# A change to a kernel

A Trainium2 kernel in raw Bass. Each change is traced through the code before it is run; then its result is given, and at the end why.

## The inputs

From the reference program:

~~~python
kernel_name = 'mk_adj_ffn_d1_adj_r2_86e5a4'
~~~

The reference program's inputs, by name, type and shape:

~~~text
x: float32 [512, 128]
adj: int32 [512, 512]
L0_gnn_h_neigh: float32 [512, 128]
L0_gnn_Wq: float32 [128, 128]
L0_gnn_bq: float32 [128]
L0_gnn_Wk: float32 [128, 128]
L0_gnn_bk: float32 [128]
L0_gnn_Wv: float32 [128, 128]
L0_gnn_bv: float32 [128]
L0_gnn_Wo: float32 [128, 128]
L0_gnn_bo: float32 [128]
L0_gnn_E: float32 [2, 128]
L0_ffn_Wr: float32 [128, 8]
L0_ffn_br: float32 [8]
L0_ffn_ln_g: float32 [8, 128]
L0_ffn_ln_b: float32 [8, 128]
L0_ffn_W1: float32 [8, 128, 512]
L0_ffn_b1: float32 [8, 512]
L0_ffn_W2: float32 [8, 512, 128]
L0_ffn_b2: float32 [8, 128]
~~~

## The kernel

This version passes the check below. Parts that the changes do not touch are left out, as marked.

~~~python
from contextlib import ExitStack
import concourse.bass as bass
from concourse import mybir
ALU = mybir.AluOpType
ACT = mybir.ActivationFunctionType
F32 = mybir.dt.float32
F32R = mybir.dt.float32r
BF16 = mybir.dt.bfloat16
I32 = mybir.dt.int32
U32 = mybir.dt.uint32
P = 128
EPS = 1e-5
MASKED = -1e9
LOWEST_MAX = -1e8
TINY = 1e-30
HEAD_ROWS = 32
PARTS = 2
def gnn_ffn_kernel(nc, x, adj, h_neigh, Wq, bq, Wk, bk, Wv, bv, Wo, bo, E, Wr, br, ln_g, ln_b, W1, b1, W2, b2, out):
    T, D = x.shape
    N = h_neigh.shape[0]
    NE, _, F = W1.shape
    NT, NI, FC = T // P, N // P, F // P
    DH = 16
    H = D // DH
    G = 4
    NG = H // G
    HT = 2
    NHALF = NT // HT
    TOK = HT * P
    NU = NHALF * NG
# ... lines 31 to 37 stand in the diff
    LEAD = NS_U + 6
    NP_RING = 2 * G
    NXE_RING = 3
    NH_RING = 8
    HALF_E = NE * FC
    C_E1, C_BK, C_BQ, NEARLY = 0, 1, 2, 3
    C_B1, C_G, C_B = NEARLY, NEARLY + NE * FC, NEARLY + NE * FC + NE
    NROWS = NE * FC + 2 * NE
    with ExitStack() as ctx:
        def sb(name, shape, dt):
            return ctx.enter_context(nc.sbuf_tensor(name, shape, dt))
        def sem(name):
            return ctx.enter_context(nc.semaphore(name))
        bank = [ctx.enter_context(nc.psum_tensor(f"bank{i}", [P, 512], F32)) for i in range(8)]
        S_BANK, X_BANK, O_BANK, MISC = [0, 1], [2, 3, 4], [5, 6], 7
        x_sb = sb("x_sb", [P, NT, D], F32)
# ... lines 54 to 56 left out
        wo_sb = sb("wo_sb", [P, D], F32)
        row_e1 = sb("row_e1", [1, D], F32)
        rows_qk = sb("rows_qk", [2, D], F32)
        rows = sb("rows", [NROWS, D], F32)
# ... lines 61 to 67 left out
        ident = sb("ident", [P, P], F32)
        identb = sb("identb", [P, P], BF16)
        pick_q = sb("pick_q", [P, PARTS, H, MAXROW], F32R)
        pick_k = sb("pick_k", [P, PARTS, H, MAXROW], F32R)
        warm = sb("warm", [P, 512], BF16)
        scrap = sb("scrap", [P, 1], F32)
        half_pow = sb("half_pow", [P, NT], F32)
        euler = sb("euler", [P, HT], F32)
        expert_no = sb("expert_no", [P, NE], F32)
# ... lines 77 to 80 left out
        xn1 = sb("xn1", [P, NT, D], F32)
        xb = sb("xb", [P, NT, D], F32)
        xn1T = sb("xn1T", [P, T], F32)
# ... lines 84 to 90 stand in the diff
        KA = sb("KA", [KROWS, H, N], F32R)
        Va = sb("Va", [P, NI, H, HEAD_ROWS], F32)
        maskb = sb("maskb", [P, NT, N], BF16)
        maskT = sb("maskT", [P, NI, T], BF16)
# ... lines 95 to 102 stand in the diff
        rden = sb("rden", [P, NU, HT * G], F32)
        o_nat = sb("o_nat", [P, NHALF, HT, H, DH], F32)
        o_natT = sb("o_natT", [P, NHALF, TOK], F32)
        x2 = sb("x2", [P, NT, D], F32)
        stats2 = sb("stats2", [P, NT, 6], F32)
        mv2 = sb("mv2", [P, NT, 2], F32)
        vw = sb("vw", [P, NT, 2], F32)
        rvw = sb("rvw", [P, NT, 2], F32)
        sw = sb("sw", [P, NT], F32)
        sdb = sb("sdb", [P, NT], F32)
        xn2 = sb("xn2", [P, NT, D], F32)
        xn2T = sb("xn2T", [P, NHALF, TOK], F32)
        logits = sb("logits", [P, NT, NE], F32)
# ... lines 116 to 122 left out
        wfirst = sb("wfirst", [P, NT, NE], F32)
        wsecond = sb("wsecond", [P, NT, NE], F32)
        wexp = sb("wexp", [P, NT, NE], F32)
# ... lines 126 to 132 stand in the diff
        in_hn, in_wo, in_rows, in_bc, in_adj = (sem(n) for n in ("in_hn", "in_wo", "in_rows", "in_bc", "in_adj"))
        in_x = [sem(f"in_x_{half}") for half in range(NHALF)]
        in_e1, in_bias_rows, in_wk, in_wq, in_wv = (sem(n) for n in ("in_e1", "in_bias_rows", "in_wk", "in_wq", "in_wv"))
        e1_ready, cols_early_ready, early_done = sem("e1_ready"), sem("cols_early_ready"), sem("early_done")
        wq_done, wk_done, wv_done, wqT_ready, wkT_ready, wvT_ready, khi_ready = (
            sem(n) for n in ("wq_done", "wk_done", "wv_done", "wqT_ready", "wkT_ready", "wvT_ready", "khi_ready"))
        va_const_ready, expert_no_ready, warm_ready, half_pow_ready = (
            sem(n) for n in ("va_const_ready", "expert_no_ready", "warm_ready", "half_pow_ready"))
        in_adj2, in_bc2 = sem("in_adj2"), sem("in_bc2")
        in_small, in_w1, in_w2 = sem("in_small"), [sem(f"in_w1_{e}") for e in range(NE)], [sem(f"in_w2_{e}") for e in range(NE)]
        ident_ready, pick_zero, pick_ready, const_ready, pool_step = sem("ident_ready"), sem("pick_zero"), sem("pick_ready"), sem("const_ready"), sem("pool_step")
        dve_step, act_step = sem("dve_step"), sem("act_step")
# ... lines 145 to 152 stand in the diff
        picked, heads_ready = sem("picked"), sem("heads_ready")
        s_done, s_used = sem("s_done"), sem("s_used")
        nmax_ready, nmaxT_done, nmaxT_ready, nmax_in = sem("nmax_ready"), sem("nmaxT_done"), sem("nmaxT_ready"), sem("nmax_in")
        st_done, exp_done, pv_done, o_ready = sem("st_done"), sem("exp_done"), sem("pv_done"), sem("o_ready")
        oT_done, onat_ready, onatT_done, onatT_ready, proj_done, x2_ready = (
            sem(n) for n in ("oT_done", "onat_ready", "onatT_done", "onatT_ready", "proj_done", "x2_ready"))
        vw_ready, rvw_ready, xn2_ready, xn2T_done, xn2T_ready = (
            sem(n) for n in ("vw_ready", "rvw_ready", "xn2_ready", "xn2T_done", "xn2T_ready"))
        logits_done, gap_ready, egap_ready, wexp_ready, wexpT_done, wexpT_ready, b2_done, acc0_ready, logits_used = (
            sem(n) for n in ("logits_done", "gap_ready", "egap_ready", "wexp_ready", "wexpT_done", "wexpT_ready", "b2_done", "acc0_ready", "logits_used"))
        oT_used = sem("oT_used")
# ... lines 164 to 171 stand in the diff
        def tile_of(r):
            return r // 2 % HT, 2 * (r // (2 * HT)) + r % 2
        @block.sync
        def _(sp):
            sp.dma_start(x_sb[:, 0:HT, :], x[0:TOK, :].rearrange("(t p) d -> p t d", p=P)).then_inc(in_x[0], 16)
            sp.dma_start(w_sb[:, 1, :], Wk).then_inc(in_wk, 16)
            sp.dma_start(rows_qk[0:1, :], bk.rearrange("(a d) -> a d", a=1)).then_inc(in_bias_rows, 16)
            sp.dma_start(rows_qk[1:2, :], bq.rearrange("(a d) -> a d", a=1)).then_inc(in_bias_rows, 16)
            sp.dma_start(adj_sb[:, 0:HT, :], adj[0:TOK, :].rearrange("(t p) n -> p t n", p=P)).then_inc(in_adj, 16)
            sp.dma_start(w_sb[:, 2, :], Wv).then_inc(in_wv, 16)
            sp.dma_start(adj_sb[:, HT:NT, :], adj[TOK:T, :].rearrange("(t p) n -> p t n", p=P)).then_inc(in_adj2, 16)
            sp.dma_start(bv_bc[:], bv.partition_broadcast(P)).then_inc(in_bc, 16)
            sp.dma_start(wo_sb[:], Wo).then_inc(in_wo, 16)
            sp.dma_start(rows[0:NE * FC, :], b1.rearrange("e (c p) -> (e c) p", p=P)).then_inc(in_rows, 16)
            sp.dma_start(rows[NE * FC:NE * FC + NE, :], ln_g).then_inc(in_rows, 16)
# ... lines 187 to 197 stand in the diff
                sp.wait_ge(y_used, NE * (half + 1))
                sp.dma_start(out[half * TOK:(half + 1) * TOK, :].rearrange("(t p) d -> p t d", p=P),
                             acc[:, (NE - 1) % 2, half * HT:(half + 1) * HT, :]).then_inc(stored, 16)
            sp.wait_ge(stored, 16 * NHALF)
        @block.gpsimd
        def _(pool):
            steps = [0]
            def step(ins):
                steps[0] += 1
                ins.then_inc(pool_step, 1)
                pool.wait_ge(pool_step, steps[0])
            pool.dma_start(row_e1[:], E[1:2, :]).then_inc(in_e1, 16)
            step(pool.memset(ident[:], 0.0))
            pool.affine_select(out=ident[:], in_=ident[:], compare_op=ALU.not_equal, fill=1.0, base=0,
                               pattern=[[-1, P]], channel_multiplier=1).then_inc(ident_ready, 1)
            pool.memset(half_pow[:], -0.5)
# ... lines 214 to 217 left out
            def first_rstd(half):
                pool.wait_ge(const_ready, rest[0])
                pool.wait_ge(var1_ready, half + 1)
                pool.tensor_tensor(rstd[:, half * HT:(half + 1) * HT], var_eps[:, half * HT:(half + 1) * HT],
                                   half_pow[:, 0:HT], ALU.pow).then_inc(rstd1_ready, 1)
# ... lines 223 to 235 left out
            pool.memset(Va[:, :, :, DH:DH + 1], 1.0).then_inc(va_const_ready, 1)
# ... lines 237 to 240 left out
            for t in range(HT, NT):
                pool.tensor_scalar(maskb[:, t, :], adj_sb[:, t, :], 0.0, MASKED, ALU.is_equal, ALU.mult).then_inc(maskb2_ready, 1)
            pool.iota(expert_no[:], pattern=[[1, NE]], base=0, channel_multiplier=0,
# ... lines 244 to 249 left out
            for t in range(NT):
                last = pool.tensor_tensor(xb[:, t, :], x_sb[:, t, :], bo_bc[:], ALU.add)
            last.then_inc(xb_ready, 1)
            def w1_rest(e):
                pool.wait_ge(w1hi_ready, e + 1)
                pool.tensor_tensor(w1_part[:, e, 1, :], w1_sb[:, e, :], w1_part[:, e, 0, :].bitcast(F32),
                                   ALU.subtract).then_inc(w1part_ready, 1)
            for e in range(NE // 2):
                w1_rest(e)
# ... lines 259 to 266 stand in the diff
                    for e in range(NE // 2, NE):
# ... lines 268 to 274 stand in the diff
            pe.wait_ge(warm_ready, 1)
            keep_warm(WARM0)
            pe.wait_ge(ident_ready, 1)
            pe.wait_ge(in_hn, 16)
            for i in range(NI):
                last = pe.transpose(bank[2][:, i * P:(i + 1) * P], hn_sb[:, i, :], ident[:])
            last.then_inc(hT_done, 1)
            pe.wait_ge(in_e1, 16)
            pe.transpose(bank[MISC][:, C_E1:C_E1 + 1], row_e1[:], ident[0:1, 0:1]).then_inc(early_done, 1)
            pe.wait_ge(in_wk, 16)
            pe.transpose(bank[1][:, P:2 * P], w_sb[:, 1, :], ident[:]).then_inc(wk_done, 1)
            pe.wait_ge(in_wq, 16)
            pe.transpose(bank[6][:, 0:P], w_sb[:, 0, :], ident[:]).then_inc(wq_done, 1)
            def transpose_xn1(half):
                pe.wait_ge(xn1_ready, half + 1)
                if half == 1:
                    pe.wait_ge(msgT_ready, 1)
# ... lines 292 to 294 left out
            def project_q(half):
                pe.wait_ge(xn1T_ready, half + 1)
                pe.wait_ge(wqT_ready, 1)
                b = bank[(3, 6)[half]][:, half * TOK:(half + 1) * TOK]
                pe.matmul(b, wT[:, 0, :], xn1T[:, half * TOK:(half + 1) * TOK], start=True, stop=True).then_inc(q_done, 1)
            def transpose_wv():
                pe.wait_ge(in_wv, 16)
                pe.wait_ge(wqT_ready, 1)
                pe.transpose(bank[6][:, 0:P], w_sb[:, 2, :], ident[:]).then_inc(wv_done, 1)
            def project_v():
                pe.wait_ge(wvT_ready, 1)
                for i in range(NI):
                    last = pe.matmul(bank[5][:, i * P:(i + 1) * P], msgT[:, i * P:(i + 1) * P], wT[:, 2, :], start=True, stop=True)
                last.then_inc(v_done, 1)
# ... lines 309 to 311 left out
            pe.transpose(bank[MISC][:, C_BK:C_BQ + 1], rows_qk[:], ident[0:2, 0:2]).then_inc(early_done, 1)
            pe.wait_ge(wkT_ready, 1)
            pe.wait_ge(msgT_ready, 1)
            pe.matmul(bank[4][:], wT[:, 1, :], msgT[:], start=True, stop=True).then_inc(k_done, 1)
# ... lines 316 to 323 stand in the diff
                at = slice(0, N) if what == 0 else slice(half * TOK, (half + 1) * TOK)
# ... lines 325 to 341 stand in the diff
                t, j = tile_of(r)
                t += half * HT
                if n == NS_U:
                    pe.wait_ge(const_ready, 4)
                if n == NG * NS_U:
                    pe.wait_ge(const_ready, 5)
# ... lines 348 to 366 stand in the diff
            def transposed_scores(n):
                u, r = n // NX_U, n % NX_U
# ... lines 369 to 375 stand in the diff
                    pe.wait_ge(maskT_ready, half + 1)
                if n >= len(X_BANK):
                    pe.wait_ge(exp_done, n - len(X_BANK) + 1)
                b = bank[X_BANK[n % len(X_BANK)]]
                pe.matmul(b[:], identb[:], maskT[:, 2 * ip:2 * ip + 2, half * TOK:(half + 1) * TOK], start=True, stop=False)
                for k in range(2):
                    i = 2 * ip + k
                    last = pe.matmul(b[:, k * TOK:(k + 1) * TOK], KA[:, head, i * P:(i + 1) * P],
                                     QA[:, head, half * TOK:(half + 1) * TOK], start=False, stop=(k == 1))
                last.then_inc(st_done, 1)
            def weighted_values(q):
                u, ip = q // NIP, q % NIP
                half, g = unit[u]
# ... lines 389 to 392 left out
                pe.wait_ge(exp_done, G * (q + 1))
# ... lines 394 to 400 left out
            def transpose_output(u):
                pe.wait_ge(o_ready, u + 1)
                misc_free()
                for t in range(HT):
                    last = pe.transpose(bank[MISC][:, t * P:(t + 1) * P], O_sb[:, u, t * P:(t + 1) * P], ident[:])
                last.then_inc(oT_done, 1)
                misc_uses.append((onat_ready, u + 1))
            def transpose_normalised(half):
                misc_free()
                for t in range(HT):
                    last = pe.transpose(bank[MISC][:, t * P:(t + 1) * P],
                                        o_nat[:, half, t, :, :].rearrange("p h d -> p (h d)"), ident[:])
                last.then_inc(onatT_done, 1)
                misc_uses.append((onatT_ready, half + 1))
            def project(half):
                misc_free()
                for t in range(HT):
                    last = pe.matmul(bank[MISC][:, t * P:(t + 1) * P], o_natT[:, half, t * P:(t + 1) * P], wT[:, 3, :],
                                     start=True, stop=True)
                last.then_inc(proj_done, 1)
                misc_uses.append((x2_ready, half + 1))
            def transpose_xn2(half):
                pe.wait_ge(xn2_ready, half + 1)
                misc_free()
                for t in range(HT):
                    last = pe.transpose(bank[MISC][:, t * P:(t + 1) * P], xn2[:, half * HT + t, :], ident[:])
                last.then_inc(xn2T_done, 1)
                misc_uses.append((xn2T_ready, half + 1))
            def route(half):
                pe.wait_ge(in_small, 32)
                misc_free()
                for t in range(HT):
                    last = pe.matmul(bank[MISC][:, t * NE:(t + 1) * NE], xn2T[:, half, t * P:(t + 1) * P], wr_sb[:],
                                     start=True, stop=True)
                last.then_inc(logits_done, 1)
                misc_uses.append((logits_used, half + 1))
            def transpose_weights(half):
                pe.wait_ge(wexp_ready, half + 1)
                misc_free()
                for t in range(HT):
                    last = pe.transpose(bank[MISC][0:NE, t * P:(t + 1) * P], wexp[:, half * HT + t, :], ident[:])
                last.then_inc(wexpT_done, 1)
                misc_uses.append((wexpT_ready, half + 1))
            def output_bias(half):
                misc_free()
                for t in range(HT):
                    last = pe.matmul(bank[MISC][:, t * P:(t + 1) * P], wexpT[:, half, t * P:(t + 1) * P], b2_sb[:],
                                     start=True, stop=True)
                last.then_inc(b2_done, 1)
                misc_uses.append((acc0_ready, half + 1))
            def hidden(n):
# ... lines 452 to 455 left out
                if n < len(X_BANK):
                    pe.wait_ge(exp_done, NU * NX_U - len(X_BANK) + n + 1)
# ... lines 458 to 464 left out
            def expert_out(n):
                e, c, m = n % HALF_E // FC, n % FC, n // FC
                if n < FC:
                    pe.wait_ge(s_used, NU * NS_U)
# ... lines 469 to 478 left out
            def transpose_masks(half):
                pe.wait_ge(ident_ready, 2)
                if half == 0:
                    pe.wait_ge(maskb_ready, HT)
                else:
                    pe.wait_ge(maskb2_ready, HT)
                misc_free()
                b = bank[MISC][:].bitcast(BF16)
                for i in range(NI):
                    for k in range(HT):
                        last = pe.transpose(b[:, i * TOK + k * P:i * TOK + (k + 1) * P],
                                            maskb[:, half * HT + k, i * P:(i + 1) * P], identb[:])
                last.then_inc(mT_done, 1)
# ... lines 492 to 545 stand in the diff
                if n >= FC:
                    expert_out(n - FC)
                if n in tail:
                    tail[n]()
        @block.scalar
        def _(act):
# ... lines 552 to 554 left out
            act.dma_start(x_sb[:, HT:NT, :], x[TOK:T, :].rearrange("(t p) d -> p t d", p=P)).then_inc(in_x[1], 16)
            act.wait_ge(warm_ready, 1)
            act.activation(scrap[:], warm[:, 0:1], ACT.Exp)
            act.wait_ge(early_done, 1)
            act.activation(cols[:, C_E1:C_E1 + 1], bank[MISC][:, C_E1:C_E1 + 1], ACT.Copy).then_inc(e1_ready, 1)
            act.wait_ge(e1_ready, 1)
# ... lines 561 to 598 stand in the diff
                    act.wait_ge(pv_done, n // G - 1)
                act.activation(PT[:, n % NP_RING, :], bank[X_BANK[n % len(X_BANK)]][:], ACT.Exp).then_inc(exp_done, 1)
            def output(u):
                act.wait_ge(pv_done, NIP * (u + 1))
                act.activation(O_sb[:, u, :], bank[O_BANK[u % 2]][:, 0:TOK], ACT.Copy).then_inc(o_ready, 1)
            def w1_rounded(e):
                act.wait_ge(in_w1[e], 16)
                act.activation(w1_part[:, e, 0, :], w1_sb[:, e, :], ACT.Copy).then_inc(w1hi_ready, 1)
            def from_misc(done, dst, ready, half, rows_=P):
                act.wait_ge(done, half + 1)
                act.activation(dst, bank[MISC][0:rows_, 0:TOK], ACT.Copy).then_inc(ready, 1)
# ... lines 610 to 629 stand in the diff
                act.activation(hid[:, n % NH_RING, :], bank[X_BANK[(NU * NX_U + n) % len(X_BANK)]][:, 0:TOK], ACT.Gelu,
# ... lines 631 to 643 stand in the diff
            steps = [0]
            def step(ins):
                steps[0] += 1
                ins.then_inc(dve_step, 1)
                dve.wait_ge(dve_step, steps[0])
            def first_norm(half):
                ts = range(half * HT, (half + 1) * HT)
                dve.wait_ge(in_x[half], 16)
                for t in ts:
                    last = dve.bn_stats(stats[:, t, :], x_sb[:, t, :])
                step(last)
                for t in ts:
                    last = dve.bn_aggr(mv[:, t, :], stats[:, t, :])
                step(last)
                dve.tensor_scalar(var_eps[:, half * HT:(half + 1) * HT], mv[:, half * HT:(half + 1) * HT, 1], EPS, None,
                                  ALU.add).then_inc(var1_ready, 1)
            def first_norm_b(half):
                dve.wait_ge(rstd1_ready, half + 1)
                for t in range(half * HT, (half + 1) * HT):
                    last = dve.tensor_scalar(xn1[:, t, :], x_sb[:, t, :], mv[:, t, 0:1], rstd[:, t:t + 1], ALU.subtract, ALU.mult)
                last.then_inc(xn1_ready, 1)
# ... lines 665 to 674 stand in the diff
            first_norm(0)
            dve.wait_ge(pick_zero, 2)
            dve.wait_ge(ident_ready, 1)
            head_rows = ident[:].rearrange("p (h d) -> p h d", d=DH).unsqueeze(2).broadcast_to([P, H, 2, DH])
            for part in range(PARTS):
                q_cols = pick_q[:, part, :, :].rearrange("p h (c r d) -> p h c r d", c=2, d=DH)[:, :, part, :, :]
                k_cols = pick_k[:, part, :, :].rearrange("p h (r c d) -> p h r c d", c=2, d=DH)[:, :, :, part, :]
                dve.tensor_copy(q_cols, head_rows).then_inc(pick_ready, 1)
                dve.tensor_copy(k_cols, head_rows).then_inc(pick_ready, 1)
            first_norm_b(0)
# ... lines 685 to 699 stand in the diff
            first_norm_b(1)
            def values():
# ... lines 702 to 704 left out
                for i in range(NI):
                    last = dve.tensor_tensor(Va[:, i, :, 0:DH], bank[5][:, i * P:(i + 1) * P].rearrange("p (h d) -> p h d", d=DH),
                                             bv_bc[:].rearrange("p (h d) -> p h d", d=DH), ALU.add)
                last.then_inc(va_ready, 1)
            def maximum(n):
                u, r = n // NS_U, n % NS_U
# ... lines 711 to 713 left out
                if n == NG * NS_U:
                    dve.wait_ge(maskb2_ready, HT)
                dve.wait_ge(s_done, n + 1)
# ... lines 717 to 729 stand in the diff
                o = bank[MISC][:, 0:TOK].rearrange("p (t j r) -> p t j r", t=HT, j=G)
                d = den[:, u, :].rearrange("p (t j) -> p t j", j=G)
                step(dve.tensor_scalar(d, o[:, :, :, DH], TINY, None, ALU.max))
                step(dve.reciprocal(rden[:, u, :], den[:, u, :]))
                for t in range(HT):
                    r = rden[:, u, t * G:(t + 1) * G].unsqueeze(2).broadcast_to([P, G, DH])
                    last = dve.tensor_tensor(o_nat[:, half, t, G * g:G * g + G, :], o[:, t, :, 0:DH], r, ALU.mult)
                last.then_inc(onat_ready, 1)
            def second_norms(half):
                ts = slice(half * HT, (half + 1) * HT)
                dve.wait_ge(proj_done, half + 1)
                dve.wait_ge(xb_ready, 1)
                dve.tensor_tensor(x2[:, ts, :], bank[MISC][:, 0:TOK].rearrange("p (t d) -> p t d", d=D), xb[:, ts, :],
                                  ALU.add).then_inc(x2_ready, 1)
# ... lines 744 to 746 left out
                step(last)
                for t in range(half * HT, (half + 1) * HT):
                    last = dve.bn_aggr(mv2[:, t, :], stats2[:, t, :])
                step(last)
                dve.tensor_scalar(vw[:, ts, 0], mv2[:, ts, 1], EPS, None, ALU.add)
# ... lines 752 to 762 stand in the diff
                dve.wait_ge(in_bc2, 32)
                dve.wait_ge(logits_done, half + 1)
                for t in tiles:
                    k = t - half * HT
                    last = dve.scalar_tensor_tensor(out=logits[:, t, :], in0=bank[MISC][:, k * NE:(k + 1) * NE],
                                                    scalar=sdb[:, t:t + 1], in1=br_bc[:], op0=ALU.mult, op1=ALU.add)
# ... lines 769 to 772 left out
                step(last)
                dve.tensor_tensor(gap[:, ts], top[:, ts, 1], top[:, ts, 0], ALU.subtract).then_inc(gap_ready, 1)
                for t in tiles:
                    last = dve.max_index(top_at[:, t, :], top[:, t, :], logits[:, t, :])
                step(last)
                dve.tensor_copy(top_no[:, ts, :], top_at[:, ts, 0:2])
            def router_b(half):
                ts, tiles = slice(half * HT, (half + 1) * HT), range(half * HT, (half + 1) * HT)
# ... lines 781 to 789 left out
                dve.tensor_tensor(wexp[:, ts, :], wfirst[:, ts, :], wsecond[:, ts, :], ALU.add).then_inc(wexp_ready, 1)
            def start_sum(half):
                ts = slice(half * HT, (half + 1) * HT)
                dve.wait_ge(b2_done, half + 1)
                dve.tensor_tensor(acc[:, 1, ts, :], bank[MISC][:, 0:TOK].rearrange("p (t d) -> p t d", d=D), x2[:, ts, :],
                                  ALU.add).then_inc(acc0_ready, 1)
                dve.wait_ge(acc0_ready, half + 1)
            def expert_in(m):
                half, e = m // NE, m % NE
                if e == 0:
                    dve.wait_ge(cols_ready, 1)
# ... lines 801 to 804 left out
                step(dve.tensor_scalar(xe[:, z, :], xn2T[:, half, :], cols[:, C_G + e:C_G + e + 1], cols[:, C_B + e:C_B + e + 1],
                                       ALU.mult, ALU.add))
                step(dve.tensor_copy(xe_part[:, z, 0, :], xe[:, z, :]))
                dve.tensor_tensor(xe_part[:, z, 1, :], xe[:, z, :], xe_part[:, z, 0, :].bitcast(F32), ALU.subtract).then_inc(xe_ready, 1)
            def add_expert(m):
                half, e = m // NE, m % NE
# ... lines 811 to 813 left out
                for k in range(HT):
                    t = half * HT + k
                    last = dve.scalar_tensor_tensor(out=acc[:, e % 2, t, :], in0=bank[S_BANK[m % 2]][:, k * P:(k + 1) * P],
                                                    scalar=wexp[:, t, e:e + 1], in1=acc[:, 1 - e % 2, t, :],
                                                    op0=ALU.mult, op1=ALU.add)
                last.then_inc(y_used, 1)
# ... lines 820 to 829 stand in the diff
                    normalise(0)
            normalise(1)
# ... lines 832 to 841 left out
            for m in range(NHALF * NE):
                if m + NXE_RING < NHALF * NE:
# ... lines 844 to 848 left out
                    second_norms_b(1)
                if m == 3:
# ... lines 851 to 857 stand in the diff
        'L0_ffn_b1', 'L0_ffn_W2', 'L0_ffn_b2']
_OUTS = [((512, 128), 'float32')]
def kernel(**inputs):
# ... lines 861 to 866 left out
    for name in _INS:
        a = _np.ascontiguousarray(inputs[name])
        arrays[f"in_{name}_dram"] = a
        args.append(nc.dram_tensor(f"in_{name}_dram", a.shape, _mybir.dt.from_np(a.dtype), kind="ExternalInput").ap())
    for i, (shape, dtype) in enumerate(_OUTS):
        dt = _mybir.dt.from_np(_np.dtype(dtype))
        args.append(nc.dram_tensor(f"out_{i}_dram", shape, dt, kind="ExternalOutput").ap())
# ... lines 874 to 877 left out
~~~

## The check

Each version is built for the chip and then run in the instruction-level simulator with its race detector on. The run must end, and the outputs must be finite and agree with the reference within bounds. A version can fail by a data race, a semaphore race, a deadlock, NaN or inf, wrong values, a read of memory that it has not written, or a refusal by the build. The simulator fills memory that was never written with NaN and refuses most reads of bytes that still belong to an earlier tile.

## Change 1, to the kernel above

~~~diff
--- before.py
+++ after.py
@@ -31,7 +31,7 @@
     KROWS = 96
     MAXROW = 4 * DH
     WARM0, WARM1, WARM2, WARM3, WARM4, WARM5 = 7, 3, 1, 5, 3, 3
-    assert D == P and N == 512 and T == 512 and H == 8
+    assert NE == 2 * NU and D == P and N == 512 and T == 512 and H == 8
     NS_U = HT * G
     NIP = NI // 2
     NX_U = NIP * G
@@ -84,7 +84,6 @@
         wT = sb("wT", [P, 4, D], F32)
         cols = sb("cols", [P, NEARLY + NROWS], F32)
         msgT = sb("msgT", [P, N], F32)
-        q_full = sb("q_full", [P, TOK], F32)
         q_part = sb("q_part", [P, PARTS, T], F32R)
         k_part = sb("k_part", [P, PARTS, N], F32R)
         QA = sb("QA", [KROWS, H, T], F32R)
@@ -95,8 +94,8 @@
         junk = sb("junk", [P, 2, N], BF16)
         mx = sb("mx", [P, NU, NS_U], F32)
         nmax = sb("nmax", [P, NU, NS_U], F32)
-        nmax_part = sb("nmax_part", [P, NU, HT, PARTS, G], F32R)
-        nmaxT = sb("nmaxT", [PARTS * G, NU, TOK], F32)
+        nmax_part = sb("nmax_part", [P, NU + 1, HT, PARTS * G], F32R)
+        nmaxT = sb("nmaxT", [PARTS * G, NU + 1, TOK], F32)
         PT = sb("PT", [P, NP_RING, 512], F32)
         O_sb = sb("O_sb", [P, NU, TOK], F32)
         den = sb("den", [P, NU, HT * G], F32)
@@ -126,7 +125,6 @@
         wexpT = sb("wexpT", [NE, NHALF, TOK], F32)
         w1_part = sb("w1_part", [P, NE, PARTS, F], F32R)
         xe = sb("xe", [P, NXE_RING, TOK], F32)
-        k_full = xe[:, 0:N // TOK, :].rearrange("p a n -> p (a n)")
         xe_part = sb("xe_part", [P, NXE_RING, PARTS, TOK], F32R)
         hid = PT[:, :, 0:TOK]
         acc = sb("acc", [P, 2, NT, D], F32)
@@ -145,8 +143,8 @@
         var1_ready, rstd1_ready, xn1_ready, xn1T_ready = sem("var1_ready"), sem("rstd1_ready"), sem("xn1_ready"), sem("xn1T_ready")
         xT_done, w_done, hT_done, rows_done, wo_done, q_done, k_done, v_done, mT_done = (
             sem(n) for n in ("xT_done", "w_done", "hT_done", "rows_done", "wo_done", "q_done", "k_done", "v_done", "mT_done"))
-        wT_ready, cols_ready, msgT_ready, kfull_ready, qpart_ready, kpart_ready = (
-            sem(n) for n in ("wT_ready", "cols_ready", "msgT_ready", "kfull_ready", "qpart_ready", "kpart_ready"))
+        wT_ready, cols_ready, msgT_ready, qpart_ready, kpart_ready = (
+            sem(n) for n in ("wT_ready", "cols_ready", "msgT_ready", "qpart_ready", "kpart_ready"))
         va_ready, maskb_ready, maskT_ready, woT_ready, xb_ready = (
             sem(n) for n in ("va_ready", "maskb_ready", "maskT_ready", "woT_ready", "xb_ready"))
         maskb2_ready = sem("maskb2_ready")
@@ -164,8 +162,9 @@
         w1hi_ready, w1part_ready, xe_ready, f1_done, hid_ready, f2_done, y_used, stored = (
             sem(n) for n in ("w1hi_ready", "w1part_ready", "xe_ready", "f1_done", "hid_ready", "f2_done", "y_used", "stored"))
         block = ctx.enter_context(nc.Block())
+        maxima_of = [(0, 0, G // 2), (0, G // 2, G)] + [(u, 0, G) for u in range(1, NU)]
         unit = [(half, g) for half in range(NHALF) for g in range(NG)]
-        picks = [(what, pair) for pair in range(H // 2) for what in (1, 0)]
+        picks = [(what, pair) for pair in range(H // 2) for what in (0, 1)]
         picks += [(2, pair) for pair in range(H // 2)]
         PICK_BANK = [(4, 6, 3)[n % 3] for n in range(H)] + [6] * (H // 2)
         pick_at = {0: H, 2: H + 1, 5: H + 2, 7: H + 3}
@@ -187,11 +186,12 @@
             sp.dma_start(rows[NE * FC + NE:NROWS, :], ln_b).then_inc(in_rows, 16)
             for e in range(NE):
                 sp.dma_start(w1_sb[:, e, :], W1[e]).then_inc(in_w1[e], 16)
-            for u, (half, g) in enumerate(unit):
-                sp.wait_ge(nmaxT_ready, u + 1)
-                sp.dma_start(QA[MAXROW:MAXROW + PARTS, G * g:G * g + G, half * TOK:(half + 1) * TOK].bitcast(F32),
-                             nmaxT[:, u, :]).then_inc(nmax_in, 16)
-                if u < NE // 2:
+            for m, (u, a, b) in enumerate(maxima_of):
+                half, g = unit[u]
+                sp.wait_ge(nmaxT_ready, m + 1)
+                sp.dma_start(QA[MAXROW:MAXROW + PARTS, G * g + a:G * g + b, half * TOK:(half + 1) * TOK].bitcast(F32),
+                             nmaxT[0:PARTS * (b - a), m, :]).then_inc(nmax_in, 16)
+                if b == G:
                     for e in (2 * u, 2 * u + 1):
                         sp.dma_start(w2_sb[:, e, :, :], W2[e].rearrange("(c p) d -> p c d", p=P)).then_inc(in_w2[e], 16)
             for half in range(NHALF):
@@ -259,8 +259,8 @@
             for half in range(NHALF):
                 ts = slice(half * HT, (half + 1) * HT)
                 pool.wait_ge(vw_ready, half + 1)
-                pool.tensor_tensor(rvw[:, ts, :].rearrange("p t k -> p (t k)"), vw[:, ts, :].rearrange("p t k -> p (t k)"),
-                                   half_pow[:], ALU.pow).then_inc(rvw_ready, 1)
+                for k in (1, 0):
+                    pool.tensor_tensor(rvw[:, ts, k], vw[:, ts, k], half_pow[:, 0:HT], ALU.pow).then_inc(rvw_ready, 1)
                 pool.wait_ge(gap_ready, half + 1)
                 pool.tensor_tensor(egap[:, ts], euler[:], gap[:, ts], ALU.pow).then_inc(egap_ready, 1)
                 if half == 0:
@@ -268,7 +268,7 @@
                         w1_rest(e)
         @block.tensor
         def _(pe):
-            misc_uses = [(cols_early_ready, 1)]
+            misc_uses = [(cols_early_ready, 2)]
             def keep_warm(times):
                 for _ in range(times):
                     pe.matmul(bank[2][:], warm[:, 0:P], warm[:], start=True, stop=True)
@@ -316,8 +316,6 @@
             project_q(0)
             transpose_wv()
             keep_warm(WARM1)
-            project_v()
-            keep_warm(WARM2)
             def pick(n):
                 what, pair = picks[n]
                 half = max(what - 1, 0)
@@ -325,17 +323,19 @@
                 src, pick_w = (k_part, pick_k) if what == 0 else (q_part, pick_q)
                 if what == 0:
                     pe.wait_ge(kpart_ready, 1)
-                else:
+                if what or n == PICK_BANK.index(3):
                     pe.wait_ge(qpart_ready, half + 1)
                 pe.wait_ge(pick_ready, 2 * PARTS)
                 former = [m for m in range(n) if PICK_BANK[m] == PICK_BANK[n]]
                 if former:
-                    pe.wait_ge(heads_ready, 2 * (former[-1] + 1))
+                    pe.wait_ge(heads_ready, evacuated(former[-1], 1))
                 b = bank[PICK_BANK[n]]
                 for part in range(PARTS):
                     last = pe.matmul(b[:, at], pick_w[:, part, 2 * pair:2 * pair + 2, :].rearrange("p a r -> p (a r)"),
                                      src[:, part, at], start=(part == 0), stop=(part == PARTS - 1))
                 last.then_inc(picked, 1)
+            def evacuated(n, a):
+                return 2 * (n - n % 2) + 2 * a + n % 2 + 1 if n < H else 2 * n + a + 1
             def score(n):
                 u, r = n // NS_U, n % NS_U
                 half, g = unit[u]
@@ -348,19 +348,20 @@
                 if t % HT == 0:
                     pair = (G * g + j) // 2
                     last_pick = max(picks.index((1 + half, pair)), picks.index((0, pair)))
-                    pe.wait_ge(heads_ready, 2 * last_pick + 1 + j % 2)
+                    pe.wait_ge(heads_ready, evacuated(last_pick, j % 2))
                 if n >= 2:
                     pe.wait_ge(s_used, n - 1)
                 pe.matmul(bank[S_BANK[n % 2]][:], QA[:, G * g + j, t * P:(t + 1) * P], KA[:, G * g + j, :],
                           start=True, stop=True).then_inc(s_done, 1)
-            def transpose_maxima(u):
-                pe.wait_ge(nmax_ready, u + 1)
-                misc_free()
-                for t in range(HT):
-                    last = pe.transpose(bank[MISC][0:PARTS * G, t * P:(t + 1) * P],
-                                        nmax_part[:, u, t, :, :].bitcast(F32).rearrange("p a b -> p (a b)"), ident[:])
+            def transpose_maxima(m):
+                rows_m = PARTS * (maxima_of[m][2] - maxima_of[m][1])
+                pe.wait_ge(nmax_ready, m + 1)
+                misc_free()
+                for t in range(HT):
+                    last = pe.transpose(bank[MISC][0:rows_m, t * P:(t + 1) * P],
+                                        nmax_part[:, m, t, 0:rows_m].bitcast(F32), ident[:])
                 last.then_inc(nmaxT_done, 1)
-                misc_uses.append((nmaxT_ready, u + 1))
+                misc_uses.append((nmaxT_ready, m + 1))
             def misc_free():
                 if misc_uses:
                     pe.wait_ge(*misc_uses[-1])
@@ -369,7 +370,9 @@
                 half, g = unit[u]
                 ip, head = r // G, G * g + r % G
                 if r == 0:
-                    pe.wait_ge(nmax_in, 16 * (u + 1))
+                    pe.wait_ge(nmax_in, 16 * (u + 1 + (u > 0)))
+                if n == G // 2:
+                    pe.wait_ge(nmax_in, 16 * 2)
                 if n == 0:
                     pe.wait_ge(heads_ready, 2 * H)
                 if n % (NG * NX_U) == 0:
@@ -492,54 +495,53 @@
                 misc_uses.append((maskT_ready, half + 1))
             pick(0)
             pick(1)
+            project_v()
             keep_warm(WARM3)
             pe.wait_ge(const_ready, 2)
             for n in range(NS_U):
                 score(n)
                 if n < H - 2:
                     pick(n + 2)
-                if n == 3:
+                if n == 4:
                     transpose_xn1(1)
-                if n == NS_U - 1:
-                    transpose_masks(0)
+                if n == 6:
+                    transpose_maxima(0)
+            transpose_masks(0)
             for n in range(NS_U, NS_U + 2):
                 score(n)
             pe.wait_ge(heads_ready, 2 * H)
             project_q(1)
             keep_warm(WARM4)
-            transpose_maxima(0)
-            pe.wait_ge(in_rows, 16 * 3)
-            pe.wait_ge(in_wo, 16)
-            keep_warm(2)
-            misc_free()
-            pe.transpose(bank[MISC][:, 0:NROWS], rows[:], ident[0:NROWS, 0:NROWS])
-            pe.transpose(bank[MISC][:, P:2 * P], wo_sb[:], ident[:]).then_inc(rows_done, 1)
-            misc_uses.append((woT_ready, 1))
+            transpose_maxima(1)
             score(NS_U + 2)
-            keep_warm(WARM5)
-            score(NS_U + 3)
-            keep_warm(WARM5)
-            scored = NS_U + 4
-            late = {5: lambda: transpose_masks(1), 13: lambda: transpose_output(0), 21: lambda: transpose_output(1),
-                    23: lambda: transpose_normalised(0), 25: lambda: project(0), 27: lambda: transpose_output(2),
-                    29: lambda: transpose_xn2(0), 31: lambda: route(0)}
+            scored = NS_U + 3
+            def transpose_rows():
+                pe.wait_ge(in_rows, 16 * 3)
+                pe.wait_ge(in_wo, 16)
+                misc_free()
+                pe.transpose(bank[MISC][:, 0:NROWS], rows[:], ident[0:NROWS, 0:NROWS])
+                pe.transpose(bank[MISC][:, P:2 * P], wo_sb[:], ident[:]).then_inc(rows_done, 1)
+                misc_uses.append((woT_ready, 1))
+            late = {7: transpose_rows, 5: lambda: transpose_masks(1), 13: lambda: transpose_output(0), 20: lambda: transpose_output(1),
+                    22: lambda: transpose_normalised(0), 24: lambda: project(0), 26: lambda: transpose_output(2),
+                    28: lambda: transpose_xn2(0), 30: lambda: route(0)}
             for n in range(NU * NX_U):
                 transposed_scores(n)
                 if n in pick_at:
                     pick(pick_at[n])
-                while scored < min(n + 1 + LEAD, 2 * n + 2 + NS_U + 4, NU * NS_U):
+                while scored < min(n + 1 + LEAD, 2 * n + 2 + NS_U + 3, NU * NS_U):
                     score(scored)
                     scored += 1
                 if n % NX_U == 3 and n // NX_U + 1 < NU:
-                    transpose_maxima(n // NX_U + 1)
+                    transpose_maxima(n // NX_U + 2)
                 if n % G == 1 and n >= G + 1:
                     weighted_values(n // G - 1)
                 if n in late:
                     late[n]()
             tail = {1: lambda: weighted_values(NU * NIP - 1), 3: lambda: transpose_output(3),
-                    6: lambda: transpose_weights(0), 8: lambda: output_bias(0),
-                    10: lambda: transpose_normalised(1), 12: lambda: project(1), 17: lambda: transpose_xn2(1),
-                    19: lambda: route(1), 25: lambda: transpose_weights(1), 27: lambda: output_bias(1)}
+                    8: lambda: transpose_weights(0), 10: lambda: output_bias(0),
+                    12: lambda: transpose_normalised(1), 14: lambda: project(1), 20: lambda: transpose_xn2(1),
+                    22: lambda: route(1), 27: lambda: transpose_weights(1), 29: lambda: output_bias(1)}
             for n in range(NHALF * HALF_E + FC):
                 if n < NHALF * HALF_E:
                     hidden(n)
@@ -561,38 +563,38 @@
             act.wait_ge(hT_done, 1)
             act.activation(msgT[:], bank[2][:], ACT.Identity, bias=cols[:, C_E1:C_E1 + 1]).then_inc(msgT_ready, 1)
             act.wait_ge(early_done, 2)
-            act.activation(cols[:, C_BK:C_BQ + 1], bank[MISC][:, C_BK:C_BQ + 1], ACT.Copy).then_inc(cols_early_ready, 1)
-            act.wait_ge(cols_early_ready, 1)
+            act.activation(cols[:, C_BK:C_BK + 1], bank[MISC][:, C_BK:C_BK + 1], ACT.Copy).then_inc(cols_early_ready, 1)
+            act.activation(cols[:, C_BQ:C_BQ + 1], bank[MISC][:, C_BQ:C_BQ + 1], ACT.Copy, scale=float(DH) ** -0.5).then_inc(cols_early_ready, 1)
+            act.wait_ge(cols_early_ready, 2)
             act.wait_ge(k_done, 1)
             act.activation(k_part[:, 0, :], bank[4][:], ACT.Identity, bias=cols[:, C_BK:C_BK + 1]).then_inc(khi_ready, 1)
-            act.activation(k_full[:], bank[4][:], ACT.Identity, bias=cols[:, C_BK:C_BK + 1]).then_inc(kfull_ready, 1)
             act.wait_ge(wv_done, 1)
             act.activation(wT[:, 2, :], bank[6][:, 0:P], ACT.Copy).then_inc(wvT_ready, 1)
-            def heads(n):
+            def head(n, a):
                 what, pair = picks[n]
                 at = slice(0, N) if what == 0 else slice((what - 1) * TOK, what * TOK)
                 act.wait_ge(picked, n + 1)
-                for a in range(2):
-                    act.activation((QA if what else KA)[0:MAXROW, 2 * pair + a, at],
-                                   bank[PICK_BANK[n]][64 * a:64 * (a + 1), at], ACT.Copy).then_inc(heads_ready, 1)
+                act.activation((QA if what else KA)[0:MAXROW, 2 * pair + a, at],
+                               bank[PICK_BANK[n]][64 * a:64 * (a + 1), at], ACT.Copy).then_inc(heads_ready, 1)
             def masks(half):
                 act.wait_ge(mT_done, half + 1)
                 act.activation(maskT[:, :, half * TOK:(half + 1) * TOK], bank[MISC][:].bitcast(BF16).rearrange("p (i t) -> p i t", i=NI),
                                ACT.Copy).then_inc(maskT_ready, 1)
-            def maxima(u):
-                act.wait_ge(nmaxT_done, u + 1)
-                act.activation(nmaxT[:, u, :], bank[MISC][0:PARTS * G, 0:TOK], ACT.Copy).then_inc(nmaxT_ready, 1)
-            for n in range(H):
-                heads(n)
-                if n == 5:
+            def maxima(m):
+                rows_m = PARTS * (maxima_of[m][2] - maxima_of[m][1])
+                act.wait_ge(nmaxT_done, m + 1)
+                act.activation(nmaxT[0:rows_m, m, :], bank[MISC][0:rows_m, 0:TOK], ACT.Copy).then_inc(nmaxT_ready, 1)
+            for pair in range(H // 2):
+                for a in range(2):
+                    head(2 * pair, a)
+                    head(2 * pair + 1, a)
+                if pair == 3:
+                    maxima(0)
+                if pair == 2:
                     act.wait_ge(xT_done, 2)
                     act.activation(xn1T[:, TOK:T], bank[2][:, 0:TOK], ACT.Copy).then_inc(xn1T_ready, 1)
             masks(0)
-            maxima(0)
-            act.wait_ge(rows_done, 1)
-            act.activation(cols[:, NEARLY:NEARLY + NROWS], bank[MISC][:, 0:NROWS], ACT.Copy).then_inc(cols_ready, 1)
-            act.activation(wT[:, 3, :], bank[MISC][:, P:2 * P], ACT.Copy).then_inc(woT_ready, 1)
-            act.wait_ge(cols_ready, 1)
+            maxima(1)
             def exponential(n):
                 act.wait_ge(st_done, n + 1)
                 if n >= NP_RING:
@@ -610,20 +612,27 @@
             for n in range(NU * NX_U):
                 exponential(n)
                 if n in pick_at:
-                    heads(pick_at[n])
+                    head(pick_at[n], 0)
+                    head(pick_at[n], 1)
                 if n == 5:
                     masks(1)
+                if n == 7:
+                    act.wait_ge(rows_done, 1)
+                    act.activation(cols[:, NEARLY:NEARLY + NROWS], bank[MISC][:, 0:NROWS], ACT.Copy).then_inc(cols_ready, 1)
+                    act.activation(wT[:, 3, :], bank[MISC][:, P:2 * P], ACT.Copy).then_inc(woT_ready, 1)
                 if n % NX_U == 3 and n // NX_U + 1 < NU:
-                    maxima(n // NX_U + 1)
+                    maxima(n // NX_U + 2)
                 if n % NX_U == 1 and n > NX_U:
                     output(n // NX_U - 1)
                 if n % 2 == 0 and 2 <= n < 2 + 2 * NE:
                     w1_rounded(n // 2 - 1)
-                if n == 23:
+                if n == 22:
                     from_misc(onatT_done, o_natT[:, 0, :], onatT_ready, 0)
-                if n == 29:
+                if n == 28:
                     from_misc(xn2T_done, xn2T[:, 0, :], xn2T_ready, 0)
             for n in range(NHALF * HALF_E):
+                if n == 0:
+                    act.wait_ge(cols_ready, 1)
                 act.wait_ge(f1_done, n + 1)
                 if n >= NH_RING:
                     act.wait_ge(f2_done, n - NH_RING + 1)
@@ -631,13 +640,13 @@
                                bias=cols[:, C_B1 + n % HALF_E:C_B1 + n % HALF_E + 1]).then_inc(hid_ready, 1)
                 if n == 1:
                     output(NU - 1)
-                if n == 6:
+                if n == 8:
                     from_misc(wexpT_done, wexpT[:, 0, :], wexpT_ready, 0, NE)
-                if n == 10:
+                if n == 12:
                     from_misc(onatT_done, o_natT[:, 1, :], onatT_ready, 1)
-                if n == 17:
+                if n == 20:
                     from_misc(xn2T_done, xn2T[:, 1, :], xn2T_ready, 1)
-                if n == 25:
+                if n == 27:
                     from_misc(wexpT_done, wexpT[:, 1, :], wexpT_ready, 1, NE)
         @block.vector
         def _(dve):
@@ -665,10 +674,11 @@
             def queries(half):
                 at = slice(half * TOK, (half + 1) * TOK)
                 dve.wait_ge(q_done, half + 1)
-                step(dve.tensor_scalar(q_full[:], bank[(3, 6)[half]][:, at], cols[:, C_BQ:C_BQ + 1], float(DH) ** -0.5,
-                                       ALU.add, ALU.mult))
-                step(dve.tensor_copy(q_part[:, 0, at], q_full[:]))
-                dve.tensor_tensor(q_part[:, 1, at], q_full[:], q_part[:, 0, at].bitcast(F32), ALU.subtract).then_inc(qpart_ready, 1)
+                step(dve.tensor_scalar(q_part[:, 0, at], bank[(3, 6)[half]][:, at], cols[:, C_BQ:C_BQ + 1], None, ALU.add))
+            def query_rests(half):
+                at = slice(half * TOK, (half + 1) * TOK)
+                dve.scalar_tensor_tensor(out=q_part[:, 1, at], in0=bank[(3, 6)[half]][:, at], scalar=cols[:, C_BQ:C_BQ + 1],
+                                         in1=q_part[:, 0, at].bitcast(F32), op0=ALU.add, op1=ALU.subtract).then_inc(qpart_ready, 1)
             dve.memset(warm[:], 0.0).then_inc(warm_ready, 1)
             dve.memset(pick_q[:].bitcast(F32), 0.0).then_inc(pick_zero, 1)
             dve.memset(pick_k[:].bitcast(F32), 0.0).then_inc(pick_zero, 1)
@@ -685,15 +695,16 @@
             dve.wait_ge(wk_done, 1)
             dve.tensor_copy(wT[:, 1, :], bank[1][:, P:2 * P]).then_inc(wkT_ready, 1)
             dve.wait_ge(wq_done, 1)
-            dve.tensor_copy(wT[:, 0, :], bank[6][:, 0:P]).then_inc(wqT_ready, 1)
+            dve.tensor_scalar(wT[:, 0, :], bank[6][:, 0:P], float(DH) ** -0.5, None, ALU.mult).then_inc(wqT_ready, 1)
             dve.wait_ge(xT_done, 1)
             dve.tensor_copy(xn1T[:, 0:TOK], bank[0][:, 0:TOK]).then_inc(xn1T_ready, 1)
             first_norm(1)
-            dve.wait_ge(cols_early_ready, 1)
+            dve.wait_ge(cols_early_ready, 2)
             queries(0)
             dve.wait_ge(khi_ready, 1)
-            dve.wait_ge(kfull_ready, 1)
-            dve.tensor_tensor(k_part[:, 1, :], k_full[:], k_part[:, 0, :].bitcast(F32), ALU.subtract).then_inc(kpart_ready, 1)
+            dve.scalar_tensor_tensor(out=k_part[:, 1, :], in0=bank[4][:], scalar=cols[:, C_BK:C_BK + 1],
+                                     in1=k_part[:, 0, :].bitcast(F32), op0=ALU.add, op1=ALU.subtract).then_inc(kpart_ready, 1)
+            query_rests(0)
             dve.wait_ge(in_adj, 16)
             for t in range(HT):
                 dve.tensor_scalar(maskb[:, t, :], adj_sb[:, t, :], 0.0, MASKED, ALU.is_equal, ALU.mult).then_inc(maskb_ready, 1)
@@ -717,13 +728,14 @@
                 dve.tensor_tensor_reduce(out=junk[:, n % 2, :], in0=bank[S_BANK[n % 2]][:],
                                          in1=maskb[:, unit[u][0] * HT + t, :], scale=1.0, scalar=-3e38,
                                          op0=ALU.add, op1=ALU.max, accum_out=mx[:, u, t * G + j:t * G + j + 1]).then_inc(s_used, 1)
-            def negative_maxima(u):
-                dve.wait_ge(s_used, NS_U * (u + 1))
-                nm = nmax[:, u, :].rearrange("p (t j) -> p t j", j=G)
-                step(dve.tensor_scalar(nmax[:, u, :], mx[:, u, :], LOWEST_MAX, -1.0, ALU.max, ALU.mult))
-                step(dve.tensor_copy(nmax_part[:, u, :, 0, :], nm))
-                dve.tensor_tensor(nmax_part[:, u, :, 1, :], nm, nmax_part[:, u, :, 0, :].bitcast(F32),
-                                  ALU.subtract).then_inc(nmax_ready, 1)
+            def negative_maxima(m):
+                u, a, b = maxima_of[m]
+                dve.wait_ge(s_used, NS_U * u + HT * b)
+                nm = nmax[:, u, :].rearrange("p (t j) -> p t j", j=G)[:, :, a:b]
+                parts = [nmax_part[:, m, :, part * (b - a):(part + 1) * (b - a)] for part in range(PARTS)]
+                step(dve.tensor_scalar(nm, mx[:, u, :].rearrange("p (t j) -> p t j", j=G)[:, :, a:b], LOWEST_MAX, -1.0, ALU.max, ALU.mult))
+                step(dve.tensor_copy(parts[0], nm))
+                dve.tensor_tensor(parts[1], nm, parts[0].bitcast(F32), ALU.subtract).then_inc(nmax_ready, 1)
             def normalise(u):
                 half, g = unit[u]
                 dve.wait_ge(oT_done, u + 1)
@@ -752,11 +764,12 @@
                 dve.tensor_scalar(vw[:, ts, 1], mv2[:, ts, 1], 1.0 + EPS, EPS * EPS, ALU.mult, ALU.add).then_inc(vw_ready, 1)
             def second_norms_b(half):
                 ts = slice(half * HT, (half + 1) * HT)
-                dve.wait_ge(rvw_ready, half + 1)
+                dve.wait_ge(rvw_ready, 2 * half + 1)
                 for t in range(half * HT, (half + 1) * HT):
                     last = dve.tensor_scalar(xn2[:, t, :], x2[:, t, :], mv2[:, t, 0:1], rvw[:, t, 1:2], ALU.subtract, ALU.mult)
                 last.then_inc(xn2_ready, 1)
                 step(dve.tensor_tensor(sw[:, ts], vw[:, ts, 1], rvw[:, ts, 1], ALU.mult))
+                dve.wait_ge(rvw_ready, 2 * half + 2)
                 step(dve.tensor_tensor(sdb[:, ts], sw[:, ts], rvw[:, ts, 0], ALU.mult))
             def router(half):
                 ts, tiles = slice(half * HT, (half + 1) * HT), range(half * HT, (half + 1) * HT)
@@ -820,10 +833,13 @@
                 dve.wait_ge(y_used, m + 1)
             for n in range(NU * NS_U):
                 maximum(n)
+                if n == NS_U // 2 - 1:
+                    negative_maxima(0)
                 if n % NS_U == NS_U - 1:
-                    negative_maxima(n // NS_U)
+                    negative_maxima(n // NS_U + 1)
                 if n == NS_U + 1:
                     queries(1)
+                    query_rests(1)
                 if n == NS_U + 3:
                     values()
                 if n == LEAD + 13:
@@ -851,7 +867,7 @@
                     router(1)
                 if m == 4:
                     router_b(1)
-                if m == 5:
+                if m == 6:
                     start_sum(1)
 _INS = ['x', 'adj', 'L0_gnn_h_neigh', 'L0_gnn_Wq', 'L0_gnn_bq', 'L0_gnn_Wk', 'L0_gnn_bk', 'L0_gnn_Wv', 'L0_gnn_bv',
         'L0_gnn_Wo', 'L0_gnn_bo', 'L0_gnn_E', 'L0_ffn_Wr', 'L0_ffn_br', 'L0_ffn_ln_g', 'L0_ffn_ln_b', 'L0_ffn_W1',
~~~

### Trace

1. Hunks in order.
- Assert: `NE == 2 * NU`.
- Buffers: `q_full` and `k_full` removed; `nmax_part` becomes [P, 5, 2, 8] and `nmaxT` [8, 5, 256].
- Semaphores: `kfull_ready` removed.
- `maxima_of` splits unit 0 into two entries; `picks` order becomes (0, 1) per pair.
- SP: five `nmax_in` DMAs; W2 loads when `b == G`.
- Pool: two pow operations per half on `rvw`, k=1 first.
- PE: `misc_uses` starts at `cols_early_ready` 2; `project_v()` moves from before `pick` to after `pick(1)`; new pick waits; `evacuated`; maxima, mask and rows work on bank 7 moved; `nmax_in` waits changed.
- ACT: bias columns split and scaled; heads interleaved; maxima and rows moved.
- DVE: `queries` split, K rest fused, scale folded into `wT[:, 0, :]`, `negative_maxima(m)`, `rvw_ready` counts, `start_sum(1)` at m == 6.

2. Assert and sizes. H=8, G=4, NG=2, NHALF=2, so NU=4 and NE must be 8. The old W2 loop `u < NE // 2` with e = 2u, 2u+1 covers 8 experts with four units, which agrees. The new loop reaches `b == G` at m=1..4, u=0..3, so each W2 is loaded once. Buffer growth is far below the removed `q_full`.

3. Q scaling. Old value: (q + bq)·0.25. New: weights times 0.25, bias column times 0.25, then an add. These are the same values, since 0.25 is a power of two. `queries(0)` now follows `wait_ge(cols_early_ready, 2)`, which covers both bias columns. `query_rests` reads bank 3 and `q_part[:, 0]`, and the latter is closed by the `step` in `queries`. Each fused operation has one PSUM tensor input, which is legal on VectorE.

4. K part. `khi_ready` follows ACT's write of `k_part[:, 0]`. DVE then reads bank 4 again and increments `kpart_ready`. Pick 0 writes bank 4 after `wait_ge(kpart_ready, 1)`. ACT's read of bank 4 is behind `khi_ready`, so both readers of bank 4 are covered.

5. Bank 3. `project_q(0)` fills it, and `query_rests(0)` is the last reader. Pick 2 is (0, 1) in bank 3; `n == PICK_BANK.index(3)` gives 2 and waits `qpart_ready` 1. The wait before the overwrite is therefore present.

6. Bank 6. Its uses in PE order are the transpose of `w_sb[:, 0, :]` with `wq_done`, then `transpose_wv` writing `bank[6][:, 0:P]` with `wv_done`, then pick 1 (`PICK_BANK[1]` = 6). ACT's reader is `act.activation(wT[:, 2, :], bank[6][:, 0:P], ACT.Copy).then_inc(wvT_ready, 1)`. Before the change PE ran `project_v()` first, whose first line is `pe.wait_ge(wvT_ready, 1)`, so picks came after that read. Now `pick(0)` and `pick(1)` precede `project_v()`. Does any wait of pick 1 imply `wvT_ready`?

7. Pick 1 is (what=1, pair=0). Its waits are `qpart_ready` 1 and `pick_ready` 4; `former` is empty, since pick 0 uses bank 4. `qpart_ready` comes from DVE's `query_rests(0)`, behind `kpart_ready`'s producer, behind `khi_ready`. ACT increments `khi_ready` before it waits `wv_done` and reads bank 6. DVE never waits `wvT_ready` on this path, and pick 0 adds only `kpart_ready`. The keep-warm matmuls have no wait. Nothing therefore orders PE's write of bank 6 columns 0:256 after ACT's read of columns 0:128. The PSUM page of the Trainium skill says a TensorE write and a ScalarE read of one bank and quadrant must be guarded by a semaphore. Typical timing may put the read first, but no semaphore edge says so.

8. Evacuation counts. ACT's order per pair is (0,a0), (1,a0), (0,a1), (1,a1), with counts 1, 2, 3, 4. `evacuated(0,0)`=1, `(1,0)`=2, `(0,1)`=3, `(1,1)`=4. Middle: `(4,1)`=8+2+0+1=11, wanted by pick 7 in bank 6. Last: `(7,1)`=12+2+1+1=16. For late picks n=8, a=0 the count is 17. All match. Score 4 needs pair 1: picks 2 and 3, wait 6, both issued after scores 0 and 1.

9. Progress on PE. `transpose_xn1(1)` sits after score 4 and ACT drains it after pair 2; picks 4 and 5 were issued after scores 2 and 3, so there is no cycle. `transpose_maxima(0)` after score 6 needs `s_used` 4. ACT drains it after pair 3, whose picks 6 and 7 came after scores 4 and 5. Then `transpose_masks(0)` and ACT `masks(0)` match, then index 1. `transpose_rows` at n=7 and ACT at n=7 match.

10. `nmax_part`. For m=0, parts lie in columns 0:2 and 2:4, and the transpose takes 0:4. For m=1, `s_used` 8 covers j=2,3. For m≥2, widths are 8. DMA target partitions 64..65 for heads a..b match the row order part-major, head-minor. Every byte read was written.

11. `nmax_in`. At n=0 PE waits 16; at n=2 it waits 32. SP issues DMA m=1 on `nmaxT_ready` 2 without waiting for m=0. PE issued `transpose_maxima(1)` before its n=0 wait, so both DMAs can be in flight on one semaphore. The DMA page of the Trainium skill says such a count can be filled by the later DMA's early engine completions. The 16 is thus not tied to m=0 alone. Formerly unit 1's transpose came after PE had passed unit 0's wait. This is a second fault, of the semaphore kind. Index 2 is transposed at n=3, after the wait for 32, so later units are separated.

12. `rvw`. Pool order k=1 then k=0 gives counts 2·half+1 and 2·half+2. `xn2` uses column 1 and `sdb` column 0, after the right counts.

13. Weighing. Both the missing edge on bank 6 and the shared `nmax_in` count stand. The bank 6 pair occurs at pick 1, before any score; the `nmax_in` wait is met only at the first transposed score. The forecast is that the race detector reports the unordered PE write and ACT read of bank 6 first.

Verdict before the run: it fails with a data race (chance of passing: 6 in 100).

### Result

The version failed with a data race.

~~~text
PsumBankConflict: PSUM bank conflict (core 0): PE WRITE(bank6) and the earlier Activation READ(bank6) both use PSUM bank 6, partitions 0-31, and nothing orders them: the earlier instruction is Activation instruction #10 and engine PE is only synchronized with Activation instructions through #9.
Prior Instruction I-1215 : ACT Activation wait:S[wv_done]>=1 out=[dt.float32@wT_set+256:[[512, 128], [1, 128]]] in=[dt.float32@bank6_set:[[512, 128], [1, 128]], 0, 1, 0] func=ActivationFunctionType.Copy  update:S[wvT_ready]++1
Current Instruction I-215 :  PE Matmult wait:S[pick_ready]>=4 out=[dt.float32@bank6_set:[[512, 128], [1, 256]]] in=[dt.float32r@q_part_set:[[1024, 128], [1, 256]], dt.float32r@pick_q_set:[[1024, 128], [1, 128]]] start_tensor_calc=True stop_tensor_calc=False tile_size=(128, 128) tile_position=(0, 0) 
~~~

## Trying a fix

Steps 6 and 7 found this fault: PE I-215 is `pick(1)` writing bank 6, unordered after Activation #10 (I-1215), whose read increments `wvT_ready`; PE is synchronized only through #9. A wait before `pick(1)` supplies the edge. Step 11's shared `nmax_in` count is mended too.

~~~diff
--- before.py
+++ after.py
@@ -190,4 +190,6 @@
                 half, g = unit[u]
                 sp.wait_ge(nmaxT_ready, m + 1)
+                if m == 1:
+                    sp.wait_ge(nmax_in, 16)
                 sp.dma_start(QA[MAXROW:MAXROW + PARTS, G * g + a:G * g + b, half * TOK:(half + 1) * TOK].bitcast(F32),
                              nmaxT[0:PARTS * (b - a), m, :]).then_inc(nmax_in, 16)
@@ -495,4 +497,5 @@
                 misc_uses.append((maskT_ready, half + 1))
             pick(0)
+            pe.wait_ge(wvT_ready, 1)
             pick(1)
             project_v()
~~~

`wvT_ready` is incremented by the very read that `pick(1)` must follow. ACT needs only `wv_done` and earlier PE results for it, so the wait adds no cycle. SP now starts the second maxima DMA after the first completes, so its increments are ordered after the 16 that PE counts. That DMA needs no PE progress once `nmaxT_ready` is 1. The main risk is a second fault hidden behind this early message, perhaps in the reordered bank 7 uses. Chance of passing: 79 in 100.

The patched version passed the check.

The run confirms that the patched version passes the check; it was not run on a chip. The patch cures the bank 6 fault. The SP hunk, which no run tested alone, gives up the overlap of the first two `nmax_in` DMAs. "ACT needs only `wv_done` and earlier PE results" is false: ACT also waits `warm_ready` from DVE. "That DMA", if the second, needs `nmaxT_ready` 2, hence PE's `transpose_maxima(1)`, issued before PE's first `nmax_in` wait.

## Why change 1 failed

The Trainium skill's PSUM page decides the case: a TensorE write and a ScalarE access to one bank and quadrant must be ordered by semaphores, directly or through another engine. Before the change the wait at the head of `project_v()` protected the read. By that page an actual overlap on a chip raises `PSUM_COLLISION` and can spoil the read, and a late read would also take pick data as Wv. How often the timing allows this was not run.

The trace in hindsight. The forecast before the run was right, by the true cause. Steps 6 and 7 decided it.

Step 2 is false in "Buffer growth is far below the removed `q_full`": `q_full` frees 1024 bytes per partition, `nmaxT` adds 1024 and `nmax_part` adds 64, so these three together grow by 64 bytes. The build was not harmed by it.

Step 11's second fault, two DMAs in flight on `nmax_in` with a wait for 16, did not show in the failing run, which stopped earlier. The patched version does not have it: SP waits for 16 before it issues the DMA of index 1, so that DMA's increments are ordered after those that PE counts. Whether the checker would have reported it was not run.

To carry over. When a block with a wait is moved later on an engine's queue, list the memory that the instructions between its old and new place read or write, and check whether the moved wait was the one that ordered them after another engine's access. In SBUF this matters where one of the two accesses is a write to the same bytes. In PSUM it matters for any two accesses by different engines to one bank and quadrant.
